# A change to a kernel

A Trainium2 kernel in raw Bass. Each change is traced through the code before it is run; then its result is given, and at the end why.

## The inputs

From the reference program:

~~~python
kernel_name = 'mk_hybrid_d2_jaxref_r8_736aa7'
~~~

The reference program's inputs, by name, type and shape:

~~~text
L0_attn_a_x: float32 [8, 256, 128]
L0_attn_a_W_q: float32 [64, 128]
L0_attn_a_W_k: float32 [64, 128]
L0_attn_a_W_v: float32 [1024, 128]
L0_attn_a_W_nudge: float32 [16, 4, 4]
L0_attn_a_chamber_bonus: float32 [16, 16]
L0_attn_a_W_out: float32 [128, 1024]
L0_attn_a_simple_roots: float32 [4, 4]
L0_attn_b_Wq: float32 [128, 1024]
L0_attn_b_Wk: float32 [128, 512]
L0_attn_b_Wv: float32 [128, 512]
L0_attn_b_Wo: float32 [1024, 128]
L0_ffn_W1: float32 [8, 128, 512]
L0_ffn_b1: float32 [8, 512]
L0_ffn_W2: float32 [8, 512, 128]
L0_ffn_b2: float32 [8, 128]
L0_ffn_Wr: float32 [128, 8]
L0_ffn_br: float32 [8]
L1_attn_a_b: float32 [256, 256]
L1_attn_a_Wqkv: float32 [128, 384]
L1_attn_a_bqkv: float32 [384]
L1_attn_a_Wout: float32 [128, 128]
L1_attn_a_bout: float32 [128]
L1_attn_b_ln_w: float32 [128]
L1_attn_b_ln_b: float32 [128]
L1_attn_b_Wq: float32 [128, 128]
L1_attn_b_Wk: float32 [128, 128]
L1_attn_b_Wv: float32 [128, 256]
L1_attn_b_conv_q: float32 [128, 4]
L1_attn_b_conv_k: float32 [128, 4]
L1_attn_b_conv_v: float32 [256, 4]
L1_attn_b_Wb: float32 [128, 4]
L1_attn_b_Wa: float32 [128, 4]
L1_attn_b_A_log: float32 [4]
L1_attn_b_dt_bias: float32 [4]
L1_attn_b_Wg: float32 [128, 256]
L1_attn_b_norm_w: float32 [64]
L1_attn_b_Wo: float32 [256, 128]
L1_ffn_w_gate: float32 [352, 128]
L1_ffn_w_up: float32 [352, 128]
L1_ffn_w_down: float32 [128, 352]
~~~

## The kernel

This version passes the check below. Parts that the changes do not touch are left out, as marked.

~~~python
from contextlib import ExitStack
import numpy as np
import concourse.bass as bass
from concourse import mybir
from concourse.alu_op_type import AluOpType as ALU
F32 = mybir.dt.float32
BF16 = mybir.dt.bfloat16
I32 = mybir.dt.int32
U32 = mybir.dt.uint32
ACT = mybir.ActivationFunctionType
AX = mybir.AxisListType.X
P = 128
D = 128
B, T = 8, 256
NT = B * T // P
TB = T // P
# ... lines 17 to 20 left out
        self.engine, self.semaphore, self.count = engine, semaphore, 0
# ... lines 22 to 25 left out
class Scope:
    def __init__(self, nc, ctx, name):
        self.nc, self.ctx, self.name, self.sems = nc, ctx, name, []
    def sb(self, name, shape, dt=F32):
        return self.ctx.enter_context(self.nc.sbuf_tensor(f"{self.name}_{name}", shape, dt))
    def ps(self, name, shape, dt=F32):
        return self.ctx.enter_context(self.nc.psum_tensor(f"{self.name}_{name}", shape, dt))
    def sem(self, name):
        if not self.sems:
            self.ctx.callback(self.clear)
        self.sems.append(self.nc.alloc_semaphore(name=f"{self.name}_{name}"))
        return self.sems[-1]
# ... lines 38 to 44 left out
        block = ctx.enter_context(nc.Block())
        @block.sync
        def _(sp):
            sp.dma_start(g.x[:], dram["x"].rearrange("(n p) d -> p n d", p=P)).then_inc(g.x_loaded, 16)
            for name, tile, src in g.loads:
                if name not in g.groups:
                    continue
                sp.dma_start(tile, src).then_inc(g.loaded[name], 16)
# ... lines 53 to 70 left out
        def _(dve):
            dve.wait_ge(made, 9)
            nc.vector.tensor_copy(g.iota[:], g.iota_i[:, 0:32]).then_inc(made, 1)
def norm_block(nc, g, name, src, dst, dstT, gain=None, shift=None):
    GROUP = 4
    with ExitStack() as ctx:
# ... lines 77 to 82 left out
        chain, var_ready, rstd_ready, normed, turned, stored = map(
            s.sem, ("chain", "var_ready", "rstd_ready", "normed", "turned", "stored"))
        block = ctx.enter_context(nc.Block())
# ... lines 86 to 100 left out
        def _(pool):
            pool.wait_ge(var_ready, 1)
            nc.gpsimd.tensor_tensor(rstd[:], var_eps[:], g.neg_half[:, 0:NT], ALU.pow).then_inc(rstd_ready, 1)
        if dstT is not None:
            @block.tensor
            def _(pe):
                for n in range(NT):
                    pe.wait_ge(normed, n + 1)
                    nc.tensor.transpose(tp[:, n // GROUP, n % GROUP * P:n % GROUP * P + P], dst[:, n, :],
                                        g.ident[:]).then_inc(turned, 1)
# ... lines 111 to 120 left out
E_, F_ = 8, 512
NS = NT + E_ - 1
FC = F_ // P
def route_block(nc, g, r):
    with ExitStack() as ctx:
# ... lines 126 to 133 left out
        first = s.sb("first", [P, NT, E_])
# ... lines 135 to 152 left out
        chain, logits_ready, centred, exps_ready, onehot_ready, counts_ready = map(
            s.sem, ("chain", "logits_ready", "centred", "exps_ready", "onehot_ready", "counts_ready"))
        block = ctx.enter_context(nc.Block())
# ... lines 156 to 166 left out
        def _(act):
            act.wait_ge(centred, 1)
            nc.scalar.activation(ex[:], first[:], ACT.Exp).then_inc(exps_ready, 1)
# ... lines 170 to 210 left out
def experts_block(nc, g, r):
    with ExitStack() as ctx:
# ... lines 213 to 220 left out
        ps_x = s.ps("ps_x", [P, 1, F_])
        ps_h = s.ps("ps_h", [P, 2, F_])
        ps_t = s.ps("ps_t", [P, 2, F_])
# ... lines 224 to 228 left out
        block = ctx.enter_context(nc.Block())
# ... lines 230 to 248 left out
        def _(sp):
            z = 16 if r.tag == "0" else 0
            sp.wait_ge(scattered, 16 * NT + z)
            for k, (a, c) in enumerate(parts):
                sp.dma_start(xs[:, a:c, :], g.sorted_x.rearrange("(n p) d -> p n d", p=P)[:, a:c, :]).then_inc(sorted_in, 16)
            for j in range(NS):
                sp.wait_ge(y_biased, j + 1)
                sp.dma_start(g.sorted_y[j * P:(j + 1) * P, :], ys[:, j, :]).then_inc(y_out, 16)
        @block.tensor
        def _(pe):
# ... lines 259 to 269 left out
            def turn(j):
                pe.wait_ge(gelu_ready, j + 1)
                if j >= 2:
                    pe.wait_ge(hT_ready, j - 1)
                for c in range(FC):
                    ins = nc.tensor.transpose(ps_t[:, j % 2, c * P:(c + 1) * P], h[:, j % 2, c * P:(c + 1) * P], g.ident[:])
                ins.then_inc(h_turned, 1)
# ... lines 277 to 342 left out
H_, DH, DV = 16, 4, 64
# ... lines 344 to 365 left out
        block = ctx.enter_context(nc.Block())
# ... lines 367 to 404 left out
        def _(pool):
            pool.wait_ge(n2_ready, 1)
            nc.gpsimd.tensor_tensor(rnorm[:], norm2[:], g.neg_half[:], ALU.pow).then_inc(rn_ready, 1)
            pool.wait_ge(n2_ready, 2)
            nc.gpsimd.tensor_tensor(rnorm[:, 0:NT * H_], norm2[:, 0:NT * H_], g.neg_half[:, 0:NT * H_], ALU.pow).then_inc(rn_ready, 1)
# ... lines 410 to 456 left out
def chamber_attention_block(nc, g, a):
    with ExitStack() as ctx:
# ... lines 459 to 468 left out
        o_banks = s.ps("ps_o", [P, 2, 512])
        ps_o = [o_banks[:, k, 0:TB * 2 * (DV + 1)].rearrange("p (j h v) -> p j h v", j=TB, h=2) for k in range(2)]
        ps_t = s.ps("ps_t", [P, 2, 512])
# ... lines 472 to 477 left out
        block = ctx.enter_context(nc.Block())
# ... lines 479 to 510 left out
        def _(pe):
            def prepare(b):
# ... lines 513 to 536 left out
            def scores(b, h):
# ... lines 538 to 543 left out
                kT, qT = wideT[r, b % 2, 1, t, :], wideT[r, b % 2, 0, t, :]
# ... lines 545 to 593 left out
        def _(act):
            def prepare(b):
# ... lines 596 to 653 left out
def attention_block(nc, g, tag, heads, kv_heads, causal, w):
    with ExitStack() as ctx:
# ... lines 656 to 665 left out
        part = s.sb("part", [P, 2, 2, 2 * T])
# ... lines 667 to 678 left out
        ps_o = s.ps("ps_o", [P, 2, 512])
# ... lines 680 to 683 left out
        block = ctx.enter_context(nc.Block())
# ... lines 685 to 688 left out
        def _(pe):
            pe.wait_ge(g.loaded[w.group], 16 * g.n_loads[w.group])
            def prepare(b):
# ... lines 692 to 721 left out
            def turn(i):
# ... lines 723 to 765 left out
        def _(pool):
            def prepare(b):
# ... lines 768 to 804 left out
        def _(dve):
            dve.wait_ge(g.loaded[w.group], 16 * g.n_loads[w.group])
            link = Chain(dve, chain)
            def prepare(b):
                for c in range(BK):
# ... lines 810 to 812 left out
                    src = ps_q[:, 0:u * T].rearrange("p (u t) -> p u t", u=u)
                    if w.rope:
# ... lines 815 to 817 left out
                        half = P // 2
# ... lines 819 to 870 left out
IP = 384
# ... lines 872 to 877 left out
    dve_link(nc.vector.tensor_reduce(amax, src, AX, ALU.max, apply_absolute_value=True))
# ... lines 879 to 888 left out
def ffn_weights_block(nc, g):
    W = 6 * P + IP
    with ExitStack() as ctx:
# ... lines 892 to 899 left out
        cleared, loaded, chain, quantised, turned = map(s.sem, ("cleared", "loaded", "chain", "quantised", "turned"))
        block = ctx.enter_context(nc.Block())
        LAST = I_ - 2 * P
        @block.gpsimd
        def _(pool):
            nc.gpsimd.memset(raw[:], 0.0).then_inc(cleared, 1)
        @block.sync
        def _(sp):
            sp.wait_ge(cleared, 1)
            for m, src in enumerate((g.dram["L1_ffn_w_gate"], g.dram["L1_ffn_w_up"])):
                dst = raw[:, m * 3 * P:(m + 1) * 3 * P].rearrange("p (c k) -> p c k", c=3)
                sp.dma_start(dst[:, 0:2, :], src[0:2 * P, :].rearrange("(c p) k -> p c k", p=P)).then_inc(loaded, 16)
                sp.dma_start(dst[0:LAST, 2, :], src[2 * P:I_, :]).then_inc(loaded, 16)
            sp.dma_start(raw[:, 6 * P:6 * P + I_], g.dram["L1_ffn_w_down"]).then_inc(loaded, 16)
        @block.vector
        def _(dve):
            link = Chain(dve, chain)
            dve.wait_ge(loaded, 5 * 16)
            b3 = lambda m: m[:].rearrange("p (b q) -> p b q", q=QB)
            quantise_scales(link, nc, b3(raw), amax[:], scale[:], inv[:])
            link(quantise_round(link, nc, b3(raw), inv[:], b3(unit), b3(magic)))
            nc.vector.tensor_tensor(b3(unit), b3(unit), scale[:].unsqueeze(2).to_broadcast([P, W // QB, QB]),
                                    ALU.mult).then_inc(quantised, 1)
        @block.tensor
        def _(pe):
            pe.wait_ge(quantised, 1)
            for m in range(3):
                for c in range(3):
                    ins = nc.tensor.transpose(tp[:, m, c * P:(c + 1) * P], unit[:, (3 * m + c) * P:(3 * m + c + 1) * P], g.ident[:])
                ins.then_inc(turned, 1)
        @block.scalar
        def _(act):
            act.wait_ge(turned, 3)
            for m in range(2):
                nc.scalar.activation(g.wguT[:, m * I_:(m + 1) * I_], tp[:, m, 0:I_], ACT.Copy)
            nc.scalar.activation(g.wdT[:].rearrange("p c n -> p (c n)"), tp[:, 2, 0:IP], ACT.Copy)
def ffn_block(nc, g, tag):
    with ExitStack() as ctx:
# ... lines 938 to 956 left out
        ps_x = s.ps("ps_x", [P, 512])
        ps_g = s.ps("ps_g", [P, 2, 512])
        ps_u = s.ps("ps_u", [P, 2, 512])
        ps_t = s.ps("ps_t", [P, 2, 512])
        ps_y = s.ps("ps_y", [P, 512])
        (chain, xq_ready, x_turned, x_stored, gated, silu_ready, rounded, hq_ready, h_turned, h_stored, down, added,
         padded) = map(s.sem, ("chain", "xq_ready", "x_turned", "x_stored", "gated", "silu_ready", "rounded", "hq_ready",
                               "h_turned", "h_stored", "down", "added", "padded"))
        block = ctx.enter_context(nc.Block())
        hb = lambda m: m.rearrange("p (b q) -> p b q", q=QB)
        @block.gpsimd
        def _(pool):
            nc.gpsimd.memset(h[:], 0.0).then_inc(padded, 1)
            for n in range(NT):
                pool.wait_ge(rounded, n + 1)
                if n >= 2:
                    pool.wait_ge(h_turned, n - 1)
                nc.gpsimd.tensor_tensor(hb(hq[:, n % 2, :]), hb(hunit[:, n % 2, :]),
                                        hscale[:, n % 2, :].unsqueeze(2).to_broadcast([P, HB, QB]), ALU.mult).then_inc(hq_ready, 1)
        @block.tensor
        def _(pe):
# ... lines 978 to 987 left out
            def turn(n):
                pe.wait_ge(hq_ready, n + 1)
                if n >= 2:
                    pe.wait_ge(h_stored, n - 1)
                for c in range(IC):
                    ins = nc.tensor.transpose(ps_t[:, n % 2, c * P:(c + 1) * P], hq[:, n % 2, c * P:(c + 1) * P], g.ident[:])
                ins.then_inc(h_turned, 1)
# ... lines 995 to 1051 left out
DH_, HK_, HV_ = 4, 32, 64
KC = 4
VC = DH_ * HV_
def delta_project_block(nc, g, d):
    with ExitStack() as ctx:
# ... lines 1057 to 1062 left out
        ps_a = s.ps("ps_a", [P, 2, 512])
        ps_b = s.ps("ps_b", [P, 2, 512])
        ps_g = s.ps("ps_g", [P, 2, 512])
        zeroed, chain, made, stored, convolved, turned, kept, gate_made, gate_kept = map(s.sem, (
            "zeroed", "chain", "made", "stored", "convolved", "turned", "kept", "gate_made", "gate_kept"))
        block = ctx.enter_context(nc.Block())
        @block.gpsimd
        def _(pool):
            nc.gpsimd.memset(padded[:], 0.0).then_inc(zeroed, 1)
        @block.tensor
        def _(pe):
            pe.wait_ge(g.loaded["L1b"], 16 * g.n_loads["L1b"])
            for m in range(STEPS + 1):
                if m < STEPS:
# ... lines 1077 to 1079 left out
                    nc.tensor.matmul(ps_a[:, m % 2, :], lhsT=d.w_qkv[:, c * P:(c + 1) * P],
                                     rhs=g.xnT[:, k * GROUP * P:(k + 1) * GROUP * P], start=True, stop=True).then_inc(made, 1)
                if m >= 1:
# ... lines 1083 to 1089 left out
                    ins.then_inc(turned, 1)
# ... lines 1091 to 1096 left out
        def _(act):
            act.wait_ge(zeroed, 1)
            for m in range(STEPS + 1):
                if m < STEPS:
# ... lines 1101 to 1103 left out
                    nc.scalar.activation(padded[:, m % 2, :, KC - 1:], ps_a[:, m % 2, :].rearrange("p (b t) -> p b t", b=2),
                                         ACT.Copy).then_inc(stored, 1)
                if m >= 1:
                    c, k = divmod(m - 1, NT // GROUP)
                    act.wait_ge(turned, m)
# ... lines 1109 to 1111 left out
            for n in range(NT):
                act.wait_ge(gate_made, n + 1)
                nc.scalar.activation(d.gate[:, n, :], ps_g[:, n % 2, 0:VC], ACT.Silu).then_inc(gate_kept, 1)
                nc.scalar.activation(d.logits[:, n, :], ps_g[:, n % 2, VC:VC + 2 * DH_], ACT.Copy).then_inc(gate_kept, 1)
        @block.vector
        def _(dve):
            link = Chain(dve, chain)
            dve.wait_ge(g.loaded["L1b"], 16 * g.n_loads["L1b"])
            for m in range(STEPS):
                c = m // (NT // GROUP)
                dve.wait_ge(stored, m + 1)
                if m >= 2:
                    dve.wait_ge(turned, m - 1)
# ... lines 1125 to 1133 left out
def delta_decay_block(nc, g, d):
    with ExitStack() as ctx:
        s = Scope(nc, ctx, "dld")
        NH = NT * DH_
# ... lines 1138 to 1144 left out
        decay = s.sb("decay", [P, NT, DH_])
        square = s.sb("square", [P, NT, P])
        norm2 = s.sb("norm2", [P, 2, NT * DH_])
        rnorm = s.sb("rnorm", [P, 2, NT * DH_])
        aT = s.sb("aT", [NH, P])
        pT = s.sb("pT", [NH, P])
# ... lines 1151 to 1159 stand in the diff
        def _(act):
            act.wait_ge(g.loaded["L1b"], 16 * g.n_loads["L1b"])
            nc.scalar.activation(rate[:], d.A_log[:], ACT.Exp).then_inc(rate_ready, 1)
            act.wait_ge(abs_ready, 1)
            nc.scalar.activation(u[:], az[:], ACT.Exp, scale=-1.0).then_inc(exp_ready, 1)
            for m, src in enumerate((d.q, d.k)):
                if m:
                    act.wait_ge(summed2, m)
                nc.scalar.activation(square[:], src[:], ACT.Square).then_inc(squared, 1)
            act.wait_ge(exponent_ready, 1)
            nc.scalar.activation(decay[:], poly[:], ACT.Exp, scale=-1.0).then_inc(decay_ready, 1)
            nc.scalar.activation(d.beta[:], d.logits[:, :, 0:DH_], ACT.Sigmoid).then_inc(beta_ready, 1)
        @block.gpsimd
        def _(pool):
            pool.wait_ge(norm_ready, 1)
            nc.gpsimd.tensor_tensor(rnorm[:], norm2[:], g.neg_half[:, 0:2 * NH].rearrange("p (a b) -> p a b", a=2), ALU.pow).then_inc(rn_ready, 1)
        @block.tensor
        def _(pe):
            pe.wait_ge(decay_ready, 1)
            nc.tensor.transpose(ps_a[0:NH, 0:P], decay[:].rearrange("p n h -> p (n h)"), g.ident[:]).then_inc(turned, 1)
            pe.wait_ge(pT_ready, 1)
            nc.tensor.transpose(ps_p[:, 0:NH], pT[:], g.ident[0:NH, 0:NH]).then_inc(p_turned, 1)
        @block.sync
        def _(sp):
# ... lines 1184 to 1191 stand in the diff
            dve.wait_ge(g.loaded["L1b"], 16 * g.n_loads["L1b"])
            link(nc.vector.tensor_tensor(z[:], d.logits[:, :, DH_:2 * DH_], d.dt_bias[:].unsqueeze(1).to_broadcast([P, NT, DH_]), ALU.add))
            link(nc.vector.tensor_scalar(az[:], z[:], -1.0, None, ALU.mult))
            nc.vector.tensor_tensor(az[:], az[:], z[:], ALU.max).then_inc(abs_ready, 1)
            dve.wait_ge(exp_ready, 1)
# ... lines 1197 to 1207 left out
            nc.vector.tensor_tensor(poly[:], poly[:], rate[:].unsqueeze(1).to_broadcast([P, NT, DH_]), ALU.mult).then_inc(exponent_ready, 1)
# ... lines 1209 to 1217 left out
            dve.wait_ge(beta_ready, 1)
# ... lines 1219 to 1222 left out
            dve.wait_ge(turned, 1)
            link(nc.vector.tensor_copy(aT[:], ps_a[0:NH, 0:P]))
            nc.vector.tensor_tensor_scan(pT[:], aT[:], g.ones[0:NH, :], 1.0, ALU.mult, ALU.mult).then_inc(pT_ready, 1)
            dve.wait_ge(pT_ready, 1)
            nc.vector.memset(aT[:, 0:1], 0.0).then_inc(row_ready, 1)
            dve.wait_ge(p_turned, 1)
# ... lines 1229 to 1413 stand in the diff
        s = Scope(nc, ctx, "dlo")
        square = s.sb("square", [P, G4, VC])
        mean = s.sb("mean", [P, NT, DH_])
        inv = s.sb("inv", [P, NT, DH_])
        oT = s.sb("oT", [P, 2, 2 * P])
        ps_t = s.ps("ps_t", [P, 2, 512])
        ps_y = s.ps("ps_y", [P, 2, 512])
        (chain, squared, reduced, mean_ready, inv_ready, gated, turned, stored, made, added) = map(s.sem, (
            "chain", "squared", "reduced", "mean_ready", "inv_ready", "gated", "turned", "stored", "made", "added"))
        block = ctx.enter_context(nc.Block())
        NG = NT // G4
        @block.scalar
        def _(act):
# ... lines 1427 to 1430 left out
            for n in range(NT):
                act.wait_ge(turned, n + 1)
                if n >= 2:
                    act.wait_ge(made, n - 1)
                nc.scalar.activation(oT[:, n % 2, :], ps_t[:, n % 2, 0:2 * P], ACT.Copy).then_inc(stored, 1)
        @block.gpsimd
        def _(pool):
            pool.wait_ge(mean_ready, 1)
            nc.gpsimd.tensor_tensor(inv[:], mean[:], g.neg_half[:, 0:NT * DH_].rearrange("p (n h) -> p n h", h=DH_), ALU.pow).then_inc(inv_ready, 1)
        @block.tensor
        def _(pe):
            for n in range(NT + 1):
                if n < NT:
# ... lines 1444 to 1448 left out
                    ins.then_inc(turned, 1)
# ... lines 1450 to 1459 left out
        def _(dve):
# ... lines 1461 to 1466 left out
            nc.vector.tensor_scalar(mean[:], mean[:], 1.0 / HV_, EPS, ALU.mult, ALU.add).then_inc(mean_ready, 1)
# ... lines 1468 to 1481 left out
def delta(nc, g, w):
    with ExitStack() as ctx:
# ... lines 1484 to 1488 left out
        d.since = s.sb("since", [P, NT, DH_])
        d.gate = s.sb("gate", [P, NT, VC])
        d.q = s.sb("q", [P, NT, P])
        d.k = s.sb("k", [P, NT, P])
        d.v = s.sb("v", [P, NT, VC])
        with ExitStack() as inner:
            s2 = Scope(nc, inner, "dlx")
            x2 = s2.sb("x2", [P, NT, D])
# ... lines 1497 to 1508 stand in the diff
        block = ctx.enter_context(nc.Block())
        @block.sync
        def _(sp):
            sp.dma_start(out.rearrange("(n p) d -> p n d", p=P), g.x[:]).then_inc(g.stored, 16)
            sp.wait_ge(g.stored, 16)
def build(nc, dram, out):
    with ExitStack() as ctx:
# ... lines 1516 to 1519 left out
        g.xnT = s.sb("xnT", [P, NT * P])
        g.ident = s.sb("ident", [P, P])
# ... lines 1522 to 1527 left out
        g.stored = nc.alloc_semaphore(name="stored")
        g.loads, g.loaded, g.n_loads = [], {}, {}
        g.sorted_x = nc.dram_tensor("sorted_x", (NS * P, D), F32, kind="Internal").ap()
        g.sorted_y = nc.dram_tensor("sorted_y", (NS * P, D), F32, kind="Internal").ap()
        for group in ("moe", "L0a", "L0b", "L1a", "L1b"):
            g.loaded[group], g.n_loads[group] = nc.alloc_semaphore(name="loaded_" + group), 0
# ... lines 1534 to 1553 left out
        def part(name, width, src):
            tile = s.sb("d_" + name, [P, width])
            load("L1b", tile[:], src)
            return tile
# ... lines 1558 to 1560 left out
        load("L1b", d.w_o[:], dram["L1_attn_b_Wo"].rearrange("(c p) e -> p c e", p=P))
        d.A_log = part("A_log", DH_, row("L1_attn_b_A_log").broadcast_to([P, DH_]))
        d.dt_bias = part("dt_bias", DH_, row("L1_attn_b_dt_bias").broadcast_to([P, DH_]))
        d.norm_w = part("norm_w", HV_, row("L1_attn_b_norm_w").broadcast_to([P, HV_]))
        d.taps = part("taps", 4 * KC, dram["d_taps"])
# ... lines 1566 to 1572 stand in the diff
        g.late = False
        stage_groups = {0: ("L0a",), 1: ("moe",), 2: ("L0b",), 3: ("moe",), 4: ("L1a",), 5: (), 6: ("L1b",), 7: ()}
        g.groups = {group for st in STAGES for group in stage_groups[st]}
        g.wguT = s.sb("wguT", [P, 2 * I_])
        g.wdT = s.sb("wdT", [P, IC, P])
# ... lines 1578 to 1640 left out
def kernel(**inputs):
# ... lines 1642 to 1646 left out
    arrays, dram = {}, {}
    inputs = dict(inputs)
# ... lines 1649 to 1653 left out
    both = _np.zeros((P, P), _np.float32)
# ... lines 1655 to 1660 left out
    a = {k: _np.asarray(inputs[k]) for k in inputs if k.startswith("L1_attn_b_")}
    inputs["d_w_qkv"] = _np.concatenate([a["L1_attn_b_Wq"], a["L1_attn_b_Wk"], a["L1_attn_b_Wv"]], axis=1)
    inputs["d_w_gba"] = _np.concatenate([a["L1_attn_b_Wg"], a["L1_attn_b_Wb"], a["L1_attn_b_Wa"]], axis=1)
    taps = _np.concatenate([a["L1_attn_b_conv_q"], a["L1_attn_b_conv_k"], a["L1_attn_b_conv_v"]])
# ... lines 1665 to 1679 stand in the diff
    inputs["b_sin"] = _np.concatenate([_np.sin(angle), -_np.sin(angle)])
    for name, a in inputs.items():
        a = _np.asarray(a)
        if name == "L0_attn_a_x":
# ... lines 1684 to 1686 left out
        dram[name] = nc.dram_tensor(f"in_{name}", a.shape, _mybir.dt.from_np(a.dtype), kind="ExternalInput").ap()
# ... lines 1688 to 1691 left out
~~~

## The check

Each version is built for the chip and then run in the instruction-level simulator with its race detector on. The run must end, and the outputs must be finite and agree with the reference within bounds. A version can fail by a data race, a semaphore race, a deadlock, NaN or inf, wrong values, a read of memory that it has not written, or a refusal by the build. The simulator fills memory that was never written with NaN and refuses most reads of bytes that still belong to an earlier tile.

## Change 1, to the kernel above

~~~diff
--- before.py
+++ after.py
@@ -1151,9 +1151,9 @@
         ps_a = s.ps("ps_a", [P, 512])
         ps_p = s.ps("ps_p", [P, 512])
         (chain, abs_ready, exp_ready, rate_ready, exponent_ready, decay_ready, squared, summed2, norm_ready, rn_ready, turned, pT_ready, p_turned,
-         row_ready, row_out, spread, beta_ready) = map(s.sem, (
+         row_ready, row_out, beta_ready) = map(s.sem, (
              "chain", "abs_ready", "exp_ready", "rate_ready", "exponent_ready", "decay_ready", "squared", "summed2", "norm_ready", "rn_ready", "turned",
-             "pT_ready", "p_turned", "row_ready", "row_out", "spread", "beta_ready"))
+             "pT_ready", "p_turned", "row_ready", "row_out", "beta_ready"))
         block = ctx.enter_context(nc.Block())
         by_head = lambda m: m.rearrange("p n (h k) -> p (n h) k", k=HK_)
         @block.scalar
@@ -1184,8 +1184,6 @@
             sp.wait_ge(row_ready, 1)
             sp.dma_start(g.decay_rows.rearrange("(a b) -> a b", b=P), aT[:]).then_inc(row_out, 16)
             sp.wait_ge(row_out, 16)
-            sp.dma_start(d.spread[:], g.decay_rows.rearrange("(o a) -> o a", o=1).broadcast_to([P, NH * P])).then_inc(spread, 16)
-            sp.wait_ge(spread, 16)
         @block.vector
         def _(dve):
             link = Chain(dve, chain)
@@ -1229,185 +1227,322 @@
             link(nc.vector.tensor_copy(d.since[:].rearrange("p n h -> p (n h)"), ps_p[:, 0:NH]))
 def delta_rule_block(nc, g, d):
     LEVELS = 7
+    SEQS = NT // 2
     with ExitStack() as ctx:
         s = Scope(nc, ctx, "dlr")
         W = DH_ * P
-        T3 = s.sb("T3", [P, 2, 3, P])
+        half = P // 2
+        PAD = P // 2
+        T3 = s.sb("T3", [P, 2, 2, 3, P])
         sel = s.sb("sel", [P, 2, 2, DH_, P])
-        DT = s.sb("DT", [P, 2, DH_, P])
-        LT = s.sb("LT", [P, DH_, P])
-        AT = s.sb("AT", [P, 2, DH_, P])
-        M = s.sb("M", [P, DH_, P])
-        MT = s.sb("MT", [P, DH_, P])
-        X = s.sb("X", [P, LEVELS - 1, DH_, P])
-        kd = s.sb("kd", [P, P])
+        spread = s.sb("spread", [P, 4, W])
+        DT = g.xnT[:, 0:2 * W].rearrange("p (c h t) -> p c h t", c=2, h=DH_)
+        LT = g.xnT[:, 2 * W:4 * W].rearrange("p (c h t) -> p c h t", c=2, h=DH_)
+        LTm = s.sb("LTm", [P, 2, LEVELS, DH_, P])
+        AT = s.sb("AT", [P, 2, 2, DH_, P])
+        inverse = s.sb("inverse", [P, 2, 2, 2 * W + PAD])
+        X = s.sb("X", [P, 2, LEVELS - 1, DH_, P])
+        kd = s.sb("kd", [P, 2, P])
         rhs = s.sb("rhs", [P, VC])
-        tmp = s.sb("tmp", [P, VC])
-        U = s.sb("U", [P, VC])
+        from_state = s.sb("from_state", [P, 2, VC])
+        U = s.sb("U", [P, 2, VC])
         S = s.sb("S", [P, DH_, HV_])
         ps_t = s.ps("ps_t", [P, 512])
         ps_g = s.ps("ps_g", [P, 512])
         ps_a = s.ps("ps_a", [P, 512])
-        ps_x = s.ps("ps_x", [P, 512])
-        ps_m = s.ps("ps_m", [P, 512])
-        ps_n = s.ps("ps_n", [P, 512])
+        ps_x = s.ps("ps_x", [P, 2, DH_ * half])
+        ps_m = s.ps("ps_m", [P, 2, 2, DH_ * half])
         ps_u = s.ps("ps_u", [P, 2, VC])
         ps_o = s.ps("ps_o", [P, 2, VC])
-        (zeroed, chain, turned, t3_ready, sel_ready, products, lt_ready, l_turned, m0_ready, x_made, x_ready, m_made, m_ready,
-         n_made, n_ready, ks_made, rhs_ready, u_made, u_ready, kd_ready, o_made, o_ready, s_made, s_ready) = map(s.sem, (
-             "zeroed", "chain", "turned", "t3_ready", "sel_ready", "products", "lt_ready", "l_turned", "m0_ready", "x_made", "x_ready",
-             "m_made", "m_ready", "n_made", "n_ready", "ks_made", "rhs_ready", "u_made", "u_ready", "kd_ready", "o_made",
-             "o_ready", "s_made", "s_ready"))
+        (zeroed, chain, turned, t3_ready, sel_ready, products, lt_ready, masked, mt0_ready, m0_turned, m0_ready, x_made, x_ready,
+         gain_made, gain_added, kd_ready, u_made, u_ready, s_made, s_ready, kq_made, rhs_ready, o_made, o_ready, spread_in,
+         scanned) = map(s.sem, (
+             "zeroed", "chain", "turned", "t3_ready", "sel_ready", "products", "lt_ready", "masked", "mt0_ready", "m0_turned",
+             "m0_ready", "x_made", "x_ready", "gain_made", "gain_added", "kd_ready", "u_made", "u_ready", "s_made", "s_ready",
+             "kq_made", "rhs_ready", "o_made", "o_ready", "spread_in", "scanned"))
         block = ctx.enter_context(nc.Block())
-        heads = lambda ps: ps[:].rearrange("p (h c) -> p h c", h=DH_)
+        flat = lambda m: m.rearrange("p h t -> p (h t)")
+        M = lambda q, c: inverse[:, q % 2, c, 0:W].rearrange("p (h t) -> p h t", h=DH_)
+        MT = lambda q, c: inverse[:, q % 2, c, W:2 * W].rearrange("p (h t) -> p h t", h=DH_)
+        def step_of(q, lvl, c):
+            return (q * (LEVELS - 1) + lvl - 1) * 2 + c
         def halves(m, lvl, side):
             b = 1 << lvl
             return m.rearrange("p (m two b) -> p m two b", two=2, b=b)[:, :, side, :]
         def halves4(m, lvl, side):
             b = 1 << lvl
-            return m.rearrange("p h (m two b) -> p (h m) two b", two=2, b=b)[:, :, side, :]
-        def flat4(m, lvl):
-            return m.rearrange("p h (m b) -> p (h m) b", b=1 << lvl)
+            return m.rearrange("p h (m two b) -> p h m two b", two=2, b=b)[:, :, :, side, :]
+        @block.sync
+        def _(sp):
+            for n in range(NT):
+                if n >= 4:
+                    sp.wait_ge(scanned, n - 3)
+                rows = g.decay_rows[n * W:(n + 1) * W].rearrange("(o a) -> o a", o=1)
+                sp.dma_start(spread[:, n % 4, :], rows.broadcast_to([P, W])).then_inc(spread_in, 16)
         @block.gpsimd
         def _(pool):
+            nc.gpsimd.memset(LTm[:], 0.0).then_inc(zeroed, 1)
             nc.gpsimd.memset(X[:], 0.0).then_inc(zeroed, 1)
+            pool.wait_ge(g.loaded["L1b"], 16 * g.n_loads["L1b"])
+            pool.wait_ge(zeroed, 2)
+            for n in range(NT):
+                p, c = divmod(n, 2)
+                pool.wait_ge(lt_ready, 2 * n + 1)
+                for lvl in range(LEVELS):
+                    if lvl == 0 and n >= 2:
+                        pool.wait_ge(mt0_ready, n - 1)
+                    if lvl and p:
+                        pool.wait_ge(x_made, step_of(p - 1, lvl, c) + 1)
+                    mask = d.level_mask[:, lvl * half:(lvl + 1) * half].rearrange("p (m b) -> p m b", b=1 << lvl).unsqueeze(1)
+                    nc.gpsimd.tensor_tensor(halves4(LTm[:, c, lvl], lvl, 1), halves4(LT[:, c], lvl, 1),
+                                            mask.to_broadcast([P, DH_, half >> lvl, 1 << lvl]), ALU.mult).then_inc(masked, 1)
         @block.tensor
         def _(pe):
-            for n in range(NT):
+            def turn(n):
+                p, c = divmod(n, 2)
                 if n:
-                    pe.wait_ge(sel_ready, 2 * n)
                     pe.wait_ge(t3_ready, n)
+                if p:
+                    pe.wait_ge(m0_ready, 2 * p)
                 for m, src in enumerate((d.q, d.k, d.kb)):
                     ins = nc.tensor.transpose(ps_t[:, m * P:(m + 1) * P], src[:, n, :], g.ident[:])
                 ins.then_inc(turned, 1)
+            def product(n):
+                p, c = divmod(n, 2)
                 pe.wait_ge(t3_ready, n + 1)
                 pe.wait_ge(sel_ready, 2 * n + 2)
                 if n:
                     pe.wait_ge(lt_ready, 2 * n)
-                kT = T3[:, n % 2, 1, :]
-                nc.tensor.matmul(ps_g[:], lhsT=kT, rhs=sel[:, n % 2, 0].rearrange("p h t -> p (h t)"), start=True, stop=True)
-                nc.tensor.matmul(ps_a[:], lhsT=kT, rhs=sel[:, n % 2, 1].rearrange("p h t -> p (h t)"), start=True, stop=True).then_inc(products, 1)
-                pe.wait_ge(lt_ready, 2 * n + 1)
+                kT = T3[:, p % 2, c, 1, :]
+                nc.tensor.matmul(ps_g[:], lhsT=kT, rhs=flat(sel[:, c, 0]), start=True, stop=True)
+                nc.tensor.matmul(ps_a[:], lhsT=kT, rhs=flat(sel[:, c, 1]), start=True, stop=True).then_inc(products, 1)
+            def turn_first(n):
+                p, c = divmod(n, 2)
+                pe.wait_ge(t3_ready, 2 * p + 2)
+                if c:
+                    pe.wait_ge(m0_ready, n)
+                pe.wait_ge(mt0_ready, n + 1)
                 for h in range(DH_):
-                    ins = nc.tensor.transpose(ps_x[:, h * P:(h + 1) * P], LT[:, h, :], g.ident[:])
-                ins.then_inc(l_turned, 1)
-                pe.wait_ge(m0_ready, 2 * n + 2)
-                for lvl in range(1, LEVELS):
-                    i = n * (LEVELS - 1) + lvl - 1
-                    k = n * (LEVELS - 2) + lvl - 1
-                    if lvl >= 2:
-                        pe.wait_ge(m_ready, k)
-                        pe.wait_ge(n_ready, i)
-                    half = P // 2
+                    ins = nc.tensor.transpose(ps_t[:, h * P:(h + 1) * P], MT(p, c)[:, h, :], g.ident[:])
+                ins.then_inc(m0_turned, 1)
+            def below(q, lvl, c):
+                i = step_of(q, lvl, c)
+                if lvl == 1:
+                    pe.wait_ge(m0_ready, 2 * q + c + 1)
+                else:
+                    pe.wait_ge(gain_added, i - 1)
+                pe.wait_ge(masked, (2 * q + c) * LEVELS + lvl + 1)
+                for h in range(DH_):
+                    ins = nc.tensor.matmul(ps_x[:, c, h * half:(h + 1) * half], lhsT=LTm[:, c, lvl, h, :],
+                                           rhs=halves(M(q, c)[:, h, :], lvl, 0), start=True, stop=True)
+                ins.then_inc(x_made, 1)
+            def gain(q, lvl, c):
+                i = step_of(q, lvl, c)
+                if i >= 2:
+                    pe.wait_ge(gain_added, i - 1)
+                pe.wait_ge(x_ready, i + 1)
+                if lvl < LEVELS - 1:
                     for h in range(DH_):
-                        ins = nc.tensor.matmul(ps_x[:, h * half:(h + 1) * half], lhsT=LT[:, h, :], rhs=halves(M[:, h, :], lvl, 0),
-                                               start=True, stop=True)
-                    ins.then_inc(x_made, 1)
-                    pe.wait_ge(x_ready, i + 1)
-                    if lvl < LEVELS - 1:
-                        for h in range(DH_):
-                            ins = nc.tensor.matmul(ps_m[:, h * half:(h + 1) * half], lhsT=MT[:, h, :], rhs=halves(X[:, lvl - 1, h, :], lvl, 0), start=True, stop=True)
-                        ins.then_inc(m_made, 1)
-                    for h in range(DH_):
-                        ins = nc.tensor.matmul(ps_n[:, h * half:(h + 1) * half], lhsT=X[:, lvl - 1, h, :], rhs=halves(MT[:, h, :], lvl, 1),
-                                               start=True, stop=True)
-                    ins.then_inc(n_made, 1)
-                pe.wait_ge(n_ready, (n + 1) * (LEVELS - 1))
-                second = n % TB
-                if second:
-                    pe.wait_ge(s_ready, n // TB + 1)
-                    nc.tensor.matmul(ps_u[:, 1, :], lhsT=T3[:, n % 2, 2, :], rhs=S[:].rearrange("p h v -> p (h v)"), start=True, stop=True).then_inc(ks_made, 1)
-                pe.wait_ge(rhs_ready, n + 1)
+                        nc.tensor.matmul(ps_m[:, c, 0, h * half:(h + 1) * half], lhsT=MT(q, c)[:, h, :],
+                                         rhs=halves(X[:, c, lvl - 1, h, :], lvl, 0), start=True, stop=True)
                 for h in range(DH_):
-                    ins = nc.tensor.matmul(ps_u[:, 0, h * HV_:(h + 1) * HV_], lhsT=MT[:, h, :], rhs=rhs[:, h * HV_:(h + 1) * HV_], start=True, stop=True)
+                    ins = nc.tensor.matmul(ps_m[:, c, 1, h * half:(h + 1) * half], lhsT=X[:, c, lvl - 1, h, :],
+                                           rhs=halves(MT(q, c)[:, h, :], lvl, 1), start=True, stop=True)
+                ins.then_inc(gain_made, 1)
+            def solve(r, c):
+                n = 2 * r + c
+                pe.wait_ge(gain_added, step_of(r, LEVELS - 1, c) + 1)
+                if n:
+                    pe.wait_ge(u_ready, n)
+                if c:
+                    pe.wait_ge(rhs_ready, r + 1)
+                for h in range(DH_):
+                    v = slice(h * HV_, (h + 1) * HV_)
+                    ins = nc.tensor.matmul(ps_u[:, 0, v], lhsT=MT(r, c)[:, h, :], rhs=rhs[:, v] if c else d.v[:, n, v],
+                                           start=True, stop=True)
                 ins.then_inc(u_made, 1)
+            def output(r, c):
+                n = 2 * r + c
                 pe.wait_ge(u_ready, n + 1)
                 if n:
                     pe.wait_ge(o_ready, n)
                 for h in range(DH_):
-                    ins = nc.tensor.matmul(ps_o[:, 0, h * HV_:(h + 1) * HV_], lhsT=AT[:, n % 2, h, :], rhs=U[:, h * HV_:(h + 1) * HV_], start=True, stop=True)
-                if second:
-                    ins = nc.tensor.matmul(ps_u[:, 1, :], lhsT=T3[:, n % 2, 0, :], rhs=S[:].rearrange("p h v -> p (h v)"), start=True, stop=True)
+                    v = slice(h * HV_, (h + 1) * HV_)
+                    ins = nc.tensor.matmul(ps_o[:, 0, v], lhsT=AT[:, r % 2, c, h, :], rhs=U[:, c, v], start=True, stop=True)
+                if c:
                     ins.then_inc(o_made, 1)
                 else:
-                    pe.wait_ge(kd_ready, n // TB + 1)
-                    ins = nc.tensor.matmul(ps_o[:, 1, :], lhsT=kd[:], rhs=U[:], start=True, stop=True)
-                    ins.then_inc(o_made, 1)
+                    pe.wait_ge(kd_ready, r + 1)
+                    nc.tensor.matmul(ps_o[:, 1, :], lhsT=kd[:, r % 2, :], rhs=U[:, c, :], start=True, stop=True).then_inc(s_made, 1)
+            def read_state(r):
+                pe.wait_ge(s_ready, r + 1)
+                if r:
+                    pe.wait_ge(rhs_ready, r)
+                nc.tensor.matmul(ps_u[:, 1, :], lhsT=T3[:, r % 2, 1, 2, :], rhs=flat(S[:]), start=True, stop=True)
+                nc.tensor.matmul(ps_o[:, 1, :], lhsT=T3[:, r % 2, 1, 0, :], rhs=flat(S[:]), start=True, stop=True).then_inc(kq_made, 1)
+            for step in range(SEQS + 2):
+                p, q, r = step, step - 1, step - 2
+                prepare, invert, finish = p < SEQS, 0 <= q < SEQS, r >= 0
+                for lvl in range(1, LEVELS):
+                    if invert:
+                        below(q, lvl, 0)
+                        below(q, lvl, 1)
+                    if finish and lvl == 1:
+                        solve(r, 0)
+                    if finish and lvl == 2:
+                        read_state(r)
+                    if finish and lvl == 3:
+                        solve(r, 1)
+                    if prepare and lvl == 1:
+                        turn(2 * p)
+                    if prepare and lvl == 3:
+                        product(2 * p)
+                    if prepare and lvl == 4:
+                        product(2 * p + 1)
+                    if prepare and lvl == 5:
+                        turn_first(2 * p)
+                    if prepare and lvl == 6:
+                        turn_first(2 * p + 1)
+                    if invert:
+                        gain(q, lvl, 0)
+                        gain(q, lvl, 1)
+                    if finish and lvl == 1:
+                        output(r, 0)
+                    if finish and lvl == 3:
+                        output(r, 1)
+                    if prepare and lvl == 2:
+                        turn(2 * p + 1)
         @block.scalar
         def _(act):
-            for n in range(NT):
+            def keep_turned(n):
+                p, c = divmod(n, 2)
                 act.wait_ge(turned, n + 1)
-                if n >= 2:
-                    act.wait_ge(o_made, n - 1)
-                nc.scalar.activation(T3[:, n % 2].rearrange("p a t -> p (a t)"), ps_t[:, 0:3 * P], ACT.Copy).then_inc(t3_ready, 1)
-                act.wait_ge(u_made, n + 1)
-                if n:
-                    act.wait_ge(o_made, n)
-                nc.scalar.activation(U[:], ps_u[:, 0, :], ACT.Copy).then_inc(u_ready, 1)
+                if p >= 2:
+                    act.wait_ge(kq_made, p - 1)
+                nc.scalar.activation(T3[:, p % 2, c].rearrange("p a t -> p (a t)"), ps_t[:, 0:3 * P], ACT.Copy).then_inc(t3_ready, 1)
+            def keep_first(n):
+                p, c = divmod(n, 2)
+                act.wait_ge(m0_turned, n + 1)
+                nc.scalar.activation(flat(M(p, c)), ps_t[:], ACT.Copy).then_inc(m0_ready, 1)
+            def keep_below(q, lvl, c):
+                if q == 0 and lvl == 1:
+                    act.wait_ge(zeroed, 2)
+                act.wait_ge(x_made, step_of(q, lvl, c) + 1)
+                nc.scalar.activation(halves4(X[:, c, lvl - 1], lvl, 0),
+                                     ps_x[:, c, :].rearrange("p (h m b) -> p h m b", h=DH_, b=1 << lvl), ACT.Copy).then_inc(x_ready, 1)
+            def keep_solved(r, c):
+                act.wait_ge(u_made, 2 * r + c + 1)
+                nc.scalar.activation(U[:, c, :], ps_u[:, 0, :], ACT.Copy).then_inc(u_ready, 1)
+            for step in range(SEQS + 2):
+                p, q, r = step, step - 1, step - 2
+                prepare, invert, finish = p < SEQS, 0 <= q < SEQS, r >= 0
+                for lvl in range(1, LEVELS):
+                    if invert:
+                        keep_below(q, lvl, 0)
+                        keep_below(q, lvl, 1)
+                    if finish and lvl == 1:
+                        keep_solved(r, 0)
+                    if finish and lvl == 3:
+                        keep_solved(r, 1)
+                    if prepare and lvl == 1:
+                        keep_turned(2 * p)
+                    if prepare and lvl == 2:
+                        keep_turned(2 * p + 1)
+                    if prepare and lvl == 5:
+                        keep_first(2 * p)
+                    if prepare and lvl == 6:
+                        keep_first(2 * p + 1)
         @block.vector
         def _(dve):
             dve.wait_ge(g.loaded["L1b"], 16 * g.n_loads["L1b"])
             link = Chain(dve, chain)
-            dve.wait_ge(zeroed, 1)
             row_mask = d.head_mask[:].unsqueeze(2)
-            for n in range(NT):
+            by = lambda m: m.rearrange("p (h v) -> p h v", h=DH_)
+            def scan(n):
+                p, c = divmod(n, 2)
+                dve.wait_ge(spread_in, 16 * (n + 1))
+                nc.vector.tensor_tensor_scan(flat(DT[:, c]), spread[:, n % 4, :], d.ident4[:], 0.0, ALU.mult, ALU.add).then_inc(scanned, 1)
+                dve.wait_ge(scanned, n + 1)
+                if c == 0:
+                    if p >= 2:
+                        dve.wait_ge(s_made, p - 1)
+                    nc.vector.tensor_tensor(kd[:, p % 2, :].rearrange("p (h k) -> p h k", h=DH_),
+                                            d.k[:, n, :].rearrange("p (h k) -> p h k", h=DH_),
+                                            DT[:, c, :, P - 1:P].to_broadcast([P, DH_, HK_]), ALU.mult).then_inc(kd_ready, 1)
+            def select(n):
+                p, c = divmod(n, 2)
                 dve.wait_ge(t3_ready, n + 1)
-                if n >= 2:
+                if p:
                     dve.wait_ge(products, n - 1)
                 for m, src in enumerate((2, 0)):
-                    nc.vector.tensor_tensor(sel[:, n % 2, m], ps_t[:, src * P:(src + 1) * P].unsqueeze(1).to_broadcast([P, DH_, P]),
+                    nc.vector.tensor_tensor(sel[:, c, m], T3[:, p % 2, c, src, :].unsqueeze(1).to_broadcast([P, DH_, P]),
                                             row_mask.to_broadcast([P, DH_, P]), ALU.mult).then_inc(sel_ready, 1)
-                if n >= 2:
-                    dve.wait_ge(o_made, n - 1)
-                link(nc.vector.tensor_tensor_scan(DT[:, n % 2].rearrange("p h t -> p (h t)"), d.spread[:, n * W:(n + 1) * W],
-                                                  d.ident4[:], 0.0, ALU.mult, ALU.add))
+            def decay(n):
+                p, c = divmod(n, 2)
                 dve.wait_ge(products, n + 1)
-                nc.vector.tensor_tensor(LT[:], heads(ps_g), DT[:, n % 2], ALU.mult).then_inc(lt_ready, 1)
-                nc.vector.tensor_tensor(AT[:, n % 2], heads(ps_a), DT[:, n % 2], ALU.mult).then_inc(lt_ready, 1)
-                dve.wait_ge(lt_ready, 2 * n + 1)
-                m4 = lambda k: d.level_mask[:, k * P:(k + 1) * P].unsqueeze(1).to_broadcast([P, DH_, P])
-                i4 = d.ident4[:].rearrange("p (h t) -> p h t", h=DH_)
-                link(nc.vector.tensor_tensor(MT[:], LT[:], m4(1), ALU.mult))
-                nc.vector.tensor_tensor(MT[:], MT[:], i4, ALU.add).then_inc(m0_ready, 1)
-                dve.wait_ge(l_turned, n + 1)
-                link(nc.vector.tensor_tensor(M[:], heads(ps_x), m4(0), ALU.mult))
-                nc.vector.tensor_tensor(M[:], M[:], i4, ALU.add).then_inc(m0_ready, 1)
-                if n % TB == 0:
-                    nc.vector.tensor_tensor(kd[:].rearrange("p (h k) -> p h k", h=DH_), d.k[:, n, :].rearrange("p (h k) -> p h k", h=DH_),
-                                            DT[:, n % 2, :, P - 1:P].to_broadcast([P, DH_, HK_]), ALU.mult).then_inc(kd_ready, 1)
-                    nc.vector.tensor_copy(rhs[:], d.v[:, n, :]).then_inc(rhs_ready, 1)
+                if p:
+                    dve.wait_ge(masked, (n - 1) * LEVELS)
+                nc.vector.tensor_tensor(LT[:, c], by(ps_g[:]), DT[:, c], ALU.mult).then_inc(lt_ready, 1)
+                if p >= 2:
+                    dve.wait_ge(o_made, p - 1)
+                nc.vector.tensor_tensor(AT[:, p % 2, c], by(ps_a[:]), DT[:, c], ALU.mult).then_inc(lt_ready, 1)
+            def first(n):
+                p, c = divmod(n, 2)
+                dve.wait_ge(masked, n * LEVELS + 1)
+                if p >= 2:
+                    dve.wait_ge(u_made, n - 3)
+                nc.vector.tensor_tensor(MT(p, c), LTm[:, c, 0], by(d.ident4[:]), ALU.add).then_inc(mt0_ready, 1)
+            def add_gain(q, lvl, c):
+                b = 1 << lvl
+                dve.wait_ge(gain_made, step_of(q, lvl, c) + 1)
+                if lvl < LEVELS - 1:
+                    both = inverse[:, q % 2, c, 0:2 * (W + b)].rearrange("p (w x) -> p w x", w=2)[:, :, 0:W]
+                    both = both.rearrange("p w (m two b) -> p w m two b", two=2, b=b)[:, :, :, 0, :]
+                    nc.vector.tensor_tensor(both, ps_m[:, c].rearrange("p w (m b) -> p w m b", b=b), both, ALU.add).then_inc(gain_added, 1)
+                else:
+                    last = halves4(MT(q, c), lvl, 1)
+                    nc.vector.tensor_tensor(last, ps_m[:, c, 1].rearrange("p (h m b) -> p h m b", h=DH_, b=b), last,
+                                            ALU.add).then_inc(gain_added, 1)
+            def state(r):
+                dve.wait_ge(s_made, r + 1)
+                nc.vector.tensor_tensor(S[:], by(ps_o[:, 1, :]), row_mask.to_broadcast([P, DH_, HV_]), ALU.mult).then_inc(s_ready, 1)
+                nc.vector.tensor_copy(d.o[:, 2 * r, :], ps_o[:, 0, :]).then_inc(o_ready, 1)
+            def right_side(r):
+                n = 2 * r + 1
+                since = d.since[:, n, :].unsqueeze(2).to_broadcast([P, DH_, HV_])
+                dve.wait_ge(kq_made, r + 1)
+                link(nc.vector.tensor_tensor(by(from_state[:, 0, :]), by(ps_u[:, 1, :]), since, ALU.mult))
+                nc.vector.tensor_tensor(rhs[:], d.v[:, n, :], from_state[:, 0, :], ALU.subtract).then_inc(rhs_ready, 1)
+                link(nc.vector.tensor_tensor(by(from_state[:, 1, :]), by(ps_o[:, 1, :]), since, ALU.mult))
+            def output(r):
+                dve.wait_ge(o_made, r + 1)
+                nc.vector.tensor_tensor(d.o[:, 2 * r + 1, :], ps_o[:, 0, :], from_state[:, 1, :], ALU.add).then_inc(o_ready, 1)
+            for step in range(SEQS + 2):
+                p, q, r = step, step - 1, step - 2
+                prepare, invert, finish = p < SEQS, 0 <= q < SEQS, r >= 0
                 for lvl in range(1, LEVELS):
-                    i = n * (LEVELS - 1) + lvl - 1
-                    k = n * (LEVELS - 2) + lvl - 1
-                    half = P // 2
-                    dve.wait_ge(x_made, i + 1)
-                    for h in range(DH_):
-                        px = ps_x[:, h * half:(h + 1) * half].rearrange("p (m b) -> p m b", b=1 << lvl)
-                        mask = d.level_mask[:, (lvl + 1) * P:(lvl + 1) * P + half].rearrange("p (m b) -> p m b", b=1 << lvl)
-                        ins = nc.vector.tensor_tensor(halves(X[:, lvl - 1, h, :], lvl, 0), px, mask, ALU.mult)
-                    ins.then_inc(x_ready, 1)
-                    if lvl < LEVELS - 1:
-                        dve.wait_ge(m_made, k + 1)
-                        pm = flat4(ps_m[:, 0:DH_ * half].rearrange("p (h c) -> p h c", h=DH_), lvl)
-                        nc.vector.tensor_tensor(halves4(M[:], lvl, 0), pm, halves4(M[:], lvl, 0), ALU.add).then_inc(m_ready, 1)
-                    dve.wait_ge(n_made, i + 1)
-                    pn = flat4(ps_n[:, 0:DH_ * half].rearrange("p (h c) -> p h c", h=DH_), lvl)
-                    nc.vector.tensor_tensor(halves4(MT[:], lvl, 1), pn, halves4(MT[:], lvl, 1), ALU.add).then_inc(n_ready, 1)
-                by = lambda m: m.rearrange("p (h v) -> p h v", h=DH_)
-                since = d.since[:, n, :].unsqueeze(2).to_broadcast([P, DH_, HV_])
-                if n % TB:
-                    dve.wait_ge(ks_made, n // TB + 1)
-                    link(nc.vector.tensor_tensor(by(tmp[:]), by(ps_u[:, 1, :]), since, ALU.mult))
-                    nc.vector.tensor_tensor(rhs[:], d.v[:, n, :], tmp[:], ALU.subtract).then_inc(rhs_ready, 1)
-                dve.wait_ge(o_made, n + 1)
-                dve.wait_ge(u_ready, n + 1)
-                if n % TB:
-                    link(nc.vector.tensor_tensor(by(tmp[:]), by(ps_u[:, 1, :]), since, ALU.mult))
-                    nc.vector.tensor_tensor(d.o[:, n, :], ps_o[:, 0, :], tmp[:], ALU.add).then_inc(o_ready, 1)
-                else:
-                    nc.vector.tensor_copy(d.o[:, n, :], ps_o[:, 0, :]).then_inc(o_ready, 1)
-                    nc.vector.tensor_tensor(S[:], ps_o[:, 1, :].rearrange("p (h v) -> p h v", h=DH_),
-                                            row_mask.to_broadcast([P, DH_, HV_]), ALU.mult).then_inc(s_ready, 1)
+                    if invert:
+                        add_gain(q, lvl, 0)
+                        add_gain(q, lvl, 1)
+                    if finish and lvl == 1:
+                        state(r)
+                    if finish and lvl == 2:
+                        right_side(r)
+                    if finish and lvl == 3:
+                        output(r)
+                    if prepare and lvl == 1:
+                        scan(2 * p)
+                        select(2 * p)
+                    if prepare and lvl == 2:
+                        scan(2 * p + 1)
+                        select(2 * p + 1)
+                    if prepare and lvl == 3:
+                        decay(2 * p)
+                    if prepare and lvl == 4:
+                        decay(2 * p + 1)
+                        first(2 * p)
+                    if prepare and lvl == 5:
+                        first(2 * p + 1)
 def delta_output_block(nc, g, d):
     G4 = 4
     with ExitStack() as ctx:
@@ -1497,12 +1632,9 @@
             norm_block(nc, g, "dln2", g.xn, x2, g.xnT, gain=d.ln_w[:], shift=d.ln_b[:])
         delta_project_block(nc, g, d)
         d.kb = s.sb("kb", [P, NT, P])
-        d.o = s.sb("o", [P, NT, VC])
-        with ExitStack() as inner:
-            s2 = Scope(nc, inner, "dls")
-            d.spread = s2.sb("spread", [P, NT * DH_ * P])
-            delta_decay_block(nc, g, d)
-            delta_rule_block(nc, g, d)
+        d.o = d.v
+        delta_decay_block(nc, g, d)
+        delta_rule_block(nc, g, d)
         delta_output_block(nc, g, d)
 def store_block(nc, g, out):
     with ExitStack() as ctx:
@@ -1566,7 +1698,7 @@
         d.ln_w = part("ln_w", 1, dram["L1_attn_b_ln_w"].rearrange("(p a) -> p a", a=1))
         d.ln_b = part("ln_b", 1, dram["L1_attn_b_ln_b"].rearrange("(p a) -> p a", a=1))
         d.head_mask = part("head_mask", DH_, dram["d_head_mask"])
-        d.level_mask = part("level_mask", 8 * P, dram["d_level_mask"])
+        d.level_mask = part("level_mask", 7 * P // 2, dram["d_level_mask"])
         d.ident4 = part("ident4", DH_ * P, dram["d_ident4"])
         g.decay_rows = nc.dram_tensor("decay_rows", (NT * DH_ * P,), F32, kind="Internal").ap()
         g.dram = dram
@@ -1665,15 +1797,12 @@
     inputs["d_taps"] = taps.reshape(4, P, KC).transpose(1, 0, 2).reshape(P, 4 * KC)
     inputs["d_head_mask"] = _np.repeat(_np.eye(DH_, dtype=_np.float32), HK_, axis=0)
     inputs["d_ident4"] = _np.tile(_np.eye(P, dtype=_np.float32), (1, DH_))
-    level = _np.zeros((8, P, P), _np.float32)
-    t = _np.arange(P)
-    level[0][t[1::2], t[0::2]] = -1.0
-    level[1] = level[0].T
-    for lvl in range(1, 7):
+    t, level = _np.arange(P)[:, None], []
+    for lvl in range(7):
         width = 1 << lvl
-        pair = _np.arange(P // 2) // width
-        level[lvl + 1][:, 0:P // 2] = -((t[:, None] // (2 * width) == pair[None, :]) & (t[:, None] // width % 2 == 1)).astype(_np.float32)
-    inputs["d_level_mask"] = level.transpose(1, 0, 2).reshape(P, 8 * P)
+        pair = _np.arange(P // 2)[None, :] // width
+        level.append(-((t // (2 * width) == pair) & (t // width % 2 == 0)).astype(_np.float32))
+    inputs["d_level_mask"] = _np.concatenate(level, axis=1)
     inv_freq = _np.float32(1.0) / _np.float32(10000.0) ** (_np.arange(0, D, 2, dtype=_np.float32) / _np.float32(D))
     angle = _np.outer(inv_freq, _np.arange(T, dtype=_np.float32)).astype(_np.float32)
     inputs["b_cos"] = _np.concatenate([_np.cos(angle), _np.cos(angle)])
~~~

### Trace

1. The hunks in order.
 - Decay block: semaphore `spread` goes, along with the broadcast DMA into `d.spread` and its wait.
 - Rule block buffers: `T3`, `AT`, `X`, `kd` and `U` gain a slot. `LTm`, `inverse`, `spread` and `from_state` are new. `DT` and `LT` become views of `g.xnT`.
 - Rule block PSUM: `ps_t`, `ps_g`, `ps_a`, `ps_x`, `ps_m`, `ps_u`, `ps_o`. Semaphores are renamed.
 - SP gets a load loop, Pool masks `LTm`, and PE, ACT and DVE run a three-stage pipeline over 8 pairs plus 2 steps.
 - `delta`: `d.o = d.v`, and the `dls` scope goes.
 - `build` and `kernel`: `level_mask` becomes [128, 448].

2. PSUM sizes. `ps_t`, `ps_g` and `ps_a` take a bank each. `ps_x` is [P,2,256] fp32 = 2048 bytes, one bank. `ps_m` is 4096 bytes, two banks, one per c. `ps_u` and `ps_o` take 2048 bytes each. The sum is 8 banks, so it fits exactly.

3. SBUF. The new rule block holds about 6+8+8+28+8+17+24+1+1+2+2+1 = 106 KiB. The old one held about 41.5, plus 32 for `d.spread` and 16 for `d.o`. With 2.25 KiB saved on the mask, growth is about 14 KiB. Persistent tiles are in left-out lines, so the total cannot be formed and a risk remains.

4. Mask and algebra. Level l keeps rows with `t // width % 2 == 0` in the matching pair, negated, and Pool writes only side 1 columns of `LTm`. Hence `lhsT=LTm` gives X nonzero only in side 1 rows. `gain` adds MTᵀX to side 0 columns of M and XᵀMT to side 1 columns of MT. Level 0 gives MT = I + masked LT, and M is its transpose. The block inverse is right.

5. Does the fused view in `add_gain` stay in bounds? `0:2 * (W + b)` at lvl 5 is 2·544 = 1088 = 2W+PAD. Row w=1 starts at W+b, so side 0 there is MT's side 1, and its last block ends at 2W. Level 6 takes the other branch. In bounds, and no PAD element is read.

6. Is `LTm` safe? At n=2, lvl 0 waits `mt0_ready` 1, the `first(0)` read; other levels wait `x_made` of pair p-1 at that c. `decay(n)` waits `masked` (n-1)·7, so pair p-1's masks at that c are done. The unwritten columns come from the memset, and Pool waits `zeroed` 2 before masking.

7. Deadlock, middle step p=3, q=2, r=1. ACT `keep_turned(6)` waits `kq_made` 2, from `read_state(1)` at PE lvl 2. That needs `s_ready` 2, which DVE `state(1)` gives before `select(6)` blocks on `t3_ready`. Besides earlier masks, PE's lvl 2 `below` needs only lvl 1 gains, issued earlier by DVE. The chain opens.
 DVE `first(7)` waits `masked` 50, so Pool must finish n=6, whose lvl 6 waits `x_made` of `below(2,6,0)`. That needs lvl 5 gains, which DVE issues before `first(7)`. It opens too. In steps 8 and 9 the guards remove preparation and no wait counts on it.

8. Slot reuse. `first(4)` waits `u_made` 1, that is `solve(0,0)`, the last reader of that MT slot. `kd` waits `s_made` p-1, and `AT` waits `o_made` p-1, from `output(p-2,1)`. `T3` waits `kq_made`, behind `product`, which had waited for `sel_ready`. `X` is rewritten only after a later `x_made`, which is behind the earlier gains in PE order. These hold.

9. Does `d.o = d.v` destroy an input? `state(r)` writes slice 2r after `s_made`, behind `solve(r,0)`, its reader. Slice 2r+1 is read in `right_side(r)`, whose `rhs_ready` PE waits for before `o_made`. Closed. `xnT` was last read by the projection, and `Block` separates the stages in the printed code.

10. SP loads: four DMAs can be in flight on `spread_in`, and DVE waits `16 * (n + 1)`. The Trainium skill's DMA page, on why a semaphore rises by 16, warns that a later DMA's early engine increments can fill the count before the earlier one has landed. The loads for n=0 to 3 have no wait between them, so the wait at 16 is not tied to load 0 alone. The hazard is real on the chip; whether the simulator splits the 16 is not shown.

11. Is `ps_x` safe across engines? `below(q,lvl,0)` writes `ps_x[:, 0]` and increments `x_made`; `below(q,lvl,1)` then writes `ps_x[:, 1]`. ACT's `keep_below(q,lvl,0)` waits on PE only for `x_made >= step_of+1` and reads `ps_x[:, 0]`.
 For q=0, lvl=1: PE waits `m0_ready` 2 and `masked` 9 before the second set; ACT waits `x_made` 1. Neither waits on the other, and both touch the same 2 KiB bank on all quadrants. From lvl 2 the second `below` waits `gain_added` i-1, a DVE count of the previous level, which says nothing of ACT's current read. PE writes and ACT reads one bank unordered. The Trainium skill's PSUM page says a TensorE write and a ScalarE read on one bank and quadrant collide even at disjoint columns, and raise an error.

12. More of the same in `ps_o`. `state(r)` increments `s_ready`, then copies from `ps_o[:, 0, :]`; PE's `read_state` waits `s_ready` and writes `ps_o[:, 1, :]`, possibly during that copy. Later DVE reads `ps_o[:, 1, :]` after giving `rhs_ready`. PE `output(r,1)` writes `ps_o[:, 0]` after `u_ready` and `o_ready` 2r+1, the latter already given by `state`. That pair is unordered too.

13. `ps_u` and `ps_t` for comparison. PE writes `ps_u[:, 1]` only after `s_ready`, which follows ACT's read of slot 0. `solve(r,1)` waits `rhs_ready`, after DVE's read. `select` now reads `T3`, so `ps_t` has ACT as its only reader. The conflicts are confined to `ps_x` and `ps_o`.

14. Weighing. Byte for byte the pipeline is ordered, does not deadlock, and computes the right inverse. What stands against it is first the unordered `ps_x` bank pair, met at the first inversion level, then `ps_o`. After these come the shared DMA semaphore and an unsummable space total. If the detector judged only by bytes, the version would likely pass. The forecast is a PSUM bank conflict between PE and ACT on `ps_x`.

Verdict before the run: it fails with a data race (chance of passing: 46 in 100).

### Result

The version failed with a semaphore race.

~~~text
SemaphoreRace: DVE (I-17786) waits for semaphore $131 dlr_spread_in >= 16, which can be met by SP (I-15241) (incremented it to 16) and also by SP (I-15244) (incremented it to 64): on hardware the wait may pass after either.
~~~

## Trying a fix

Step 10 found it: SP's opening loads share `dlr_spread_in`, so `scan(0)`'s wait for 16 accepts I-15241's increment to 16 or I-15244's to 64, likely loads 0 and 3. One semaphore per slot of `spread` ties each wait to its own load.

~~~diff
--- before.py
+++ after.py
@@ -1256,9 +1256,10 @@
         ps_o = s.ps("ps_o", [P, 2, VC])
         (zeroed, chain, turned, t3_ready, sel_ready, products, lt_ready, masked, mt0_ready, m0_turned, m0_ready, x_made, x_ready,
-         gain_made, gain_added, kd_ready, u_made, u_ready, s_made, s_ready, kq_made, rhs_ready, o_made, o_ready, spread_in,
+         gain_made, gain_added, kd_ready, u_made, u_ready, s_made, s_ready, kq_made, rhs_ready, o_made, o_ready,
          scanned) = map(s.sem, (
              "zeroed", "chain", "turned", "t3_ready", "sel_ready", "products", "lt_ready", "masked", "mt0_ready", "m0_turned",
              "m0_ready", "x_made", "x_ready", "gain_made", "gain_added", "kd_ready", "u_made", "u_ready", "s_made", "s_ready",
-             "kq_made", "rhs_ready", "o_made", "o_ready", "spread_in", "scanned"))
+             "kq_made", "rhs_ready", "o_made", "o_ready", "scanned"))
+        spread_in = [s.sem(f"spread_in{k}") for k in range(4)]
         block = ctx.enter_context(nc.Block())
         flat = lambda m: m.rearrange("p h t -> p (h t)")
@@ -1279,5 +1280,5 @@
                     sp.wait_ge(scanned, n - 3)
                 rows = g.decay_rows[n * W:(n + 1) * W].rearrange("(o a) -> o a", o=1)
-                sp.dma_start(spread[:, n % 4, :], rows.broadcast_to([P, W])).then_inc(spread_in, 16)
+                sp.dma_start(spread[:, n % 4, :], rows.broadcast_to([P, W])).then_inc(spread_in[n % 4], 16)
         @block.gpsimd
         def _(pool):
@@ -1461,5 +1462,5 @@
             def scan(n):
                 p, c = divmod(n, 2)
-                dve.wait_ge(spread_in, 16 * (n + 1))
+                dve.wait_ge(spread_in[n % 4], 16 * (n // 4 + 1))
                 nc.vector.tensor_tensor_scan(flat(DT[:, c]), spread[:, n % 4, :], d.ident4[:], 0.0, ALU.mult, ALU.add).then_inc(scanned, 1)
                 dve.wait_ge(scanned, n + 1)
~~~

Load n waits for `scanned` n-3, which comes after `scan(n - 4)` waited for that slot's previous load, so each semaphore has one load in flight and its counts run 16 to 64. Three more semaphores are needed, and all are allocated before `nc.Block()`. The main risk is that the first message hid the unordered bank accesses of steps 11 and 12. The byte order looks sound, so a pass is more likely than not. Chance of passing: 70 in 100.

The patched version failed with a data race.

~~~text
PsumBankConflict: PSUM bank conflict (core 0): Activation READ(dlr_ps_x) and the earlier PE WRITE(dlr_ps_x) both use PSUM bank 3, partitions 0-31, and nothing orders them: the earlier instruction is PE instruction #2905 and engine Activation is only synchronized with PE instructions through #2901. Two engines may not access one 2048-byte PSUM bank within the same 32-partition quadrant at the same time, reads included and whether or not their bytes overlap (here partitions 0-127 on PE and 0-127 on Activation): the bank is one single-ported RAM per partition and the hardware does not arbitrate. On trn2 the NEFF runs to completion and NRT reports TRAINIUM_NC_ERROR_TYPE_PSUM_COLLISION (NRT_EXEC_COMPLETED_WITH_ERR, code 1004), a colliding read can return corrupted data and a colliding Activation or DVE write is mostly dropped; measured for every pairing of a PE write, an Activation read or write and a DVE read or write in one block, clean across quadrants and across banks. Order the two with a semaphore wait, or put them on different banks. (neuron-cc's scheduler fences such pairs, in a p
~~~

### A second try, on top of the first

The `dlr_spread_in` race is gone; the bank fault that it hid shows. Activation is ordered only through PE #2901, while PE #2905 writes `dlr_ps_x` in bank 3; the four matmuls of `below(q, lvl, 1)` fit that gap. As step 11 found, `keep_below(q, lvl, 0)` waits only for slot 0. Waiting for slot 1's `x_made` count orders both writes before either read, and `gain` already holds the next writes behind `x_ready`. A PE wait for slot 0's `x_ready` between the two sets would serve too, at the cost of one more wait. The printed message is cut after its cause. Step 12's two `ps_o` pairs need the same: `read_state(r)` must wait for `o_ready` 2r+1, from the copy in `state(r)`, and the DVE read of `ps_o[:, 1]` must finish before `rhs_ready`, which `solve(r, 1)` awaits before `output(r, 1)`.

~~~diff
--- before.py
+++ after.py
@@ -1378,4 +1378,5 @@
             def read_state(r):
                 pe.wait_ge(s_ready, r + 1)
+                pe.wait_ge(o_ready, 2 * r + 1)
                 if r:
                     pe.wait_ge(rhs_ready, r)
@@ -1429,5 +1430,5 @@
                 if q == 0 and lvl == 1:
                     act.wait_ge(zeroed, 2)
-                act.wait_ge(x_made, step_of(q, lvl, c) + 1)
+                act.wait_ge(x_made, step_of(q, lvl, 1) + 1)
                 nc.scalar.activation(halves4(X[:, c, lvl - 1], lvl, 0),
                                      ps_x[:, c, :].rearrange("p (h m b) -> p h m b", h=DH_, b=1 << lvl), ACT.Copy).then_inc(x_ready, 1)
@@ -1514,6 +1515,6 @@
                 dve.wait_ge(kq_made, r + 1)
                 link(nc.vector.tensor_tensor(by(from_state[:, 0, :]), by(ps_u[:, 1, :]), since, ALU.mult))
+                link(nc.vector.tensor_tensor(by(from_state[:, 1, :]), by(ps_o[:, 1, :]), since, ALU.mult))
                 nc.vector.tensor_tensor(rhs[:], d.v[:, n, :], from_state[:, 0, :], ALU.subtract).then_inc(rhs_ready, 1)
-                link(nc.vector.tensor_tensor(by(from_state[:, 1, :]), by(ps_o[:, 1, :]), since, ALU.mult))
             def output(r):
                 dve.wait_ge(o_made, r + 1)
~~~

Both `below` sets now precede either ACT read, and the second needs only earlier masks, turns and gains, so no cycle forms. `state(r)` gives `o_ready` before PE's new wait, and both reads in `right_side` precede `rhs_ready`. A recount of `ps_t`, `ps_g`, `ps_a`, `ps_m` and `ps_u` finds their bank users ordered. No space is added. What remains is a fault in left-out lines or a wrong value that the races hid. Chance of passing: 85 in 100.

The patched version passed the check.

The pass confirms the per-slot counts and the three bank-order edits together; nothing was run on a chip, and no run tested the `ps_o` edits alone. The patch cures the faults and keeps the pipeline. It gives up ACT reading `ps_x[:, 0]` during the second `below`, an overlap that one shared bank does not allow, and `rhs_ready` now also waits behind the `ps_o[:, 1]` read. That loads 0 and 3 were the ones named stays likely.

## Why change 1 failed

The rule is in the message and in the Trainium skill's DMA page: each load's 16 is posted by engines that finish independently, so two DMAs in flight on one semaphore can fill a count before the earlier one has landed. Before the change one broadcast DMA filled `d.spread`, and SP's wait at 16 for it closed the decay block before the rule block began. A chip would be exposed too: the scan could read stale bytes of `spread[:, 0, :]`. That harm was not run.

The second fault falls under the rule that step 11 and the second message give: two engines on one bank and quadrant need an order, even at disjoint columns. Before the change PE filled `ps_x` once per level and then waited for `x_ready` before touching it again. For `ps_o`, PE wrote both slots before `o_made`, and its waits for `s_ready` and `o_ready` put DVE's reads ahead of the next write.

The trace in hindsight. Step 10 found the deciding fault, then left it open as "whether the simulator splits the 16 is not shown". The message reports a semaphore race from whole increments, so no splitting was needed.

Step 14 ranked it below `ps_x`. It called that pair first "at the first inversion level", but inversion starts at step 1, while `scan(2 * p)` runs at step 0, level 1. The DVE wait on `spread_in` comes earlier in the pipeline, and the printed loops show it. Step 14 was also wrong to call the pipeline ordered byte for byte: the wait at 16 does not prove that load 0 has landed before `scan(0)` reads its slot. The verdict's data race was the wrong kind for the first failure.

Step 11 was right, and the run after the first try reported its pair between Activation and PE on `ps_x`. The two `ps_o` orders of step 12 are missing in the printed code as well, but no run reported them, and the patched version supplies them.

To carry over. When a change puts a ring of DMA loads in flight on one semaphore, check whether each wait's count can be met only by the loads that it counts. A wait for the sum of all the loads outstanding is safe. If a load that the wait does not count is ordered neither after the wait nor after the increments that it counts, treat it as a semaphore race and rank it by where that wait stands in the loops.
